# Spreading each second-half h chunk over two quarter visits, and moving VectorE's side work ahead of the weights within each pair

A Trainium2 kernel in raw Bass, reviewed for correctness before it was run.

## The reference

~~~python
import numpy as np
import jax
import jax.numpy as jnp
def _softmax(x, axis=-1):
    return jax.nn.softmax(x, axis=axis)
def _gelu(x):
    return jax.nn.gelu(x, approximate=True)
def _silu(x):
    return jax.nn.silu(x)
def _sigmoid(x):
    return jax.nn.sigmoid(x)
def _layernorm(x, axis=-1, eps=1e-5):
    m = jnp.mean(x, axis=axis, keepdims=True)
    v = jnp.var(x, axis=axis, keepdims=True)
    return (x - m) / jnp.sqrt(v + eps)
def _scatter_add(tgt, idx, src, axis=0):
    return tgt.at[idx].add(src)
def _segment_sum(src, seg, n):
    return jax.ops.segment_sum(src, seg, n)
kernel_name = 'mk_adj_preln_d1_adj_256_915fe2'
def setup_inputs(seed: int = 0):
    np.random.seed(seed)
    _w = jnp.asarray
    def _rec_inputs():
        import jax
        import jax.numpy as jnp
        _gk = jax.random.key(seed)
        x = -0.0005207 + 1.001 * jax.random.normal(jax.random.fold_in(_gk, 1), (8192, 256), jnp.float32)
        _w = (1.0 + jnp.arange(8192, dtype=jnp.float32)) ** -0.5
        _w = _w / _w.mean()
        _pij = jnp.clip(0.00195312 * _w[:, None] * _w[None, :], 0.0, 1.0)
        _a = jax.random.uniform(jax.random.fold_in(_gk, 2), (8192, 8192)) < _pij
        adj = _a.astype(jnp.int32)
        return x, adj
    x, adj = _rec_inputs()
    def _L0_gnn_setup():
        import jax, jax.numpy as jnp
        import numpy as np
        N, D = (8192, 256)
        NEG_BIG = -9000000000000000.0
        key = jax.random.key(seed)
        k1, k2, k3 = jax.random.split(key, 3)
        h = jax.random.normal(k1, (N, D), dtype=jnp.float32)
        adj = jax.random.randint(k2, (N, N), 0, 2, dtype=jnp.int32)
        bound = np.sqrt(6.0 / (2 * D + 1)).astype(np.float32)
        a = jax.random.uniform(k3, (2 * D, 1), dtype=jnp.float32, minval=-bound, maxval=bound)
        return {'h': h, 'adj': adj, 'a': a}
    _L0_gnn_all = _L0_gnn_setup()
    _L0_gnn_in = {k: v for k, v in _L0_gnn_all.items() if k in ('a', )}
    del _L0_gnn_all
    return {
        "x": x,
        "adj": adj,
        "L0_gnn_a": _L0_gnn_in["a"],
    }
def reference(x, adj, L0_gnn_a):
    import jax
    import jax.numpy as jnp
    def _L0_gnn_ref(h, adj, a):
        import jax, jax.numpy as jnp
        import numpy as np
        N, D = (8192, 256)
        NEG_BIG = -9000000000000000.0
        d = h.shape[1]
        h1 = h @ a[:d]
        h2 = h @ a[d:]
        e = jax.nn.leaky_relu(h1 + h2.T, negative_slope=0.01)
        attention = jnp.where(adj > 0, e, NEG_BIG)
        attention = jax.nn.softmax(attention, axis=1)
        return attention @ h
    h = jnp.maximum(_layernorm(x, axis=-1), 0.0)
    x = x + _L0_gnn_ref(h, adj, L0_gnn_a)
    return x
_drawn_inputs = setup_inputs
def setup_inputs(seed=0):
    import zlib
    import numpy as np
    out = dict(_drawn_inputs(seed))
    spreads = {}
    factors = {}
    for name, (base, spread) in spreads.items():
        noise = np.random.default_rng([zlib.crc32(name.encode()), seed]).standard_normal(out[name].shape)
        drawn = base * np.exp(spread * noise) if base else spread * noise
        out[name] = jnp.asarray(drawn.astype(out[name].dtype))
    for name, factor in factors.items():
        out[name] = (out[name] * factor).astype(out[name].dtype)
    return out
~~~

## The kernel before

This version passed the check below.

~~~python
import concourse.bass as bass
from concourse import mybir
from contextlib import ExitStack
from collections import namedtuple
Visit = namedtuple("Visit", "v n0 b c0 full prev pb f pa make made nxt head tail")
def masked_graph_attention(nc, x, adj, a, out):
    f32, f32r, i32, i8 = mybir.dt.float32, mybir.dt.float32r, mybir.dt.int32, mybir.dt.int8
    f8 = mybir.dt.float8e5
    ALU = mybir.AluOpType
    ACT = mybir.ActivationFunctionType
    ds = bass.ds
    P = 128
    N, D = x.shape
    G = 4
    BLK = P * G
    NB = N // BLK
    NT = N // P
    CI, PI = 2, 4
    NTOT = NB * NB // CI
    PAIR = 2 * BLK
    WC = D + 2
    HL, LL = 4, 2
    TAIL = 6
    EPS = 1e-5
    SLOPE = 0.01
    HEADROOM = 35.0
    Q = NB // 4
    SH = NB // 2
    NPART = 3 * SH
    NFIN = 2 * SH
    WIDE = NB // CI
    x_w = x.rearrange("(c p e) d -> c p e d", p=P, e=G)
    x_t = x.rearrange("(b t p) d -> b p t d", p=P, t=G)
    out_t = out.rearrange("(b t p) d -> b p t d", p=P, t=G)
    adj_v = adj.rearrange("(b t p) j -> b p t j", p=P, t=G)
    a_row = a.rearrange("k o -> o k")
    part = nc.dram_tensor("part_sums", (SH, P, G, WC), f32, kind="Internal").ap()
    r_dram = nc.dram_tensor("r_rows", (NB, BLK), f32, kind="Internal").ap()
    r_cols = r_dram.rearrange("c (p e) -> c p e", e=G)
    ctx = ExitStack()
    with ctx:
        def sb(name, shape, dt):
            return ctx.enter_context(nc.sbuf_tensor(name, shape, dt))
        def pb(name, shape, dt):
            return ctx.enter_context(nc.psum_tensor(name, shape, dt))
        def sem(name):
            return ctx.enter_context(nc.semaphore(name))
        h_hi = sb("h_hi", [P, NT, WC], f32r)
        h_lo = sb("h_lo", [P, NT, D], f32r)
        adj_in = sb("adj_in", [P, CI, G, BLK], i32)
        mask8 = sb("mask8", [P, CI, G, BLK], f8)
        x_last = adj_in[:, 0, 0:2, :].rearrange("p u j -> p (u j)").bitcast(f32).rearrange("p (e d) -> p e d", e=G)
        mask_words = mask8[:, :, :, :].rearrange("p c t j -> p (c t j)").bitcast(f32).rearrange(
            "p (c t w) -> p c t w", c=CI, t=G)
        W = sb("W", [P, 2, PAIR], f32)
        w_hi = sb("w_hi", [P, HL, PAIR], f32r)
        w_lo = sb("w_lo", [P, LL, PAIR], f32r)
        r_rep = sb("r_rep", [P, 2, BLK], f32)
        ident = sb("ident", [P, P], f32)
        ones = sb("ones", [P, P], f32)
        xb = sb("xb", [P, G, D], f32)
        xo = sb("xo", [P, G, WC], f32)
        hq = sb("hq", [P, G, D], f32)
        hb = sb("hb", [P, G, D], f32)
        stage = sb("stage", [P, G, WC], f32)
        hsum = sb("hsum", [P, D], f32)
        hmean, hshare = hb[:, 0, :], hb[:, 1, :]
        x_bufs = [xb[:, :, :], xo[:, :, 0:D]]
        h_bufs = [hb[:, :, :], stage[:, :, 0:D]]
        prior = xo[:, :, :]
        r_all = sb("r_all", [P, NT], f32)
        g_all = sb("g_all", [P, NT], f32)
        q4 = sb("q4", [P, CI, G], f32)
        bst = sb("bst", [P, CI, G, 6], f32)
        mv = sb("mv", [P, CI, G, 2], f32)
        rstd = sb("rstd", [P, CI, G], f32)
        nmean = sb("nmean", [P, G], f32)
        shift = sb("shift", [P, CI, G], f32)
        zeros = sb("zeros", [P, G], f32)
        mhalf = sb("mhalf", [P, G], f32)
        h12 = sb("h12", [P, CI, 2, G], f32)
        anorm = sb("anorm", [P, 2], f32)
        nshift = sb("nshift", [P, 2], f32)
        nn = sb("nn", [P, 1], f32)
        dsum = sb("dsum", [P, G], f32)
        eps = sb("eps", [P, G], f32)
        half = sb("half", [P, 2], f32)
        zrow = sb("zrow", [P, G], f32)
        den = sb("den", [P, G], f32)
        rinv = sb("rinv", [P, G], f32)
        acc = pb("acc", [P, G, 512], f32)
        T = pb("T", [P, CI, BLK], f32)
        T8 = T[:, :, :].rearrange("p c w -> p (c w)").bitcast(i8).rearrange("p (c i e) -> p c e i", c=CI, e=G)
        a_ps = pb("a_ps", [P, 2 * D], f32)
        hs_ps = pb("hs_ps", [P, 512], f32)
        hs_acc = hs_ps[:, 0:D]
        r_first = acc[:, G - 1, :]
        s_a = sem("a_loaded")
        s_aps = sem("a_in_psum")
        s_adj = [sem(f"adj_loaded{i}") for i in range(CI)]
        s_x = [sem("x_even_loaded"), sem("x_odd_loaded")]
        s_xres = sem("x_rows_of_block_loaded")
        s_xlast = sem("x_of_last_block_loaded")
        s_tail = sem("last_block_step")
        s_rd = sem("r_stored")
        s_rr = sem("r_rep_loaded")
        s_r0 = sem("r_rep_first_ready")
        s_lay = sem("r_first_laid_out")
        s_const = sem("constants_ready")
        s_pool = sem("pool_step")
        s_mask = sem("mask_ready")
        s_gate = sem("convert_gate")
        s_pgate = sem("scale_gate")
        s_lgate = sem("load_gate")
        s_hq = sem("h_scaled")
        s_vgate = sem("aggregate_gate")
        s_T = sem("mask_transposed")
        s_w = sem("w_ready")
        s_hi = sem("hi_ready")
        s_lo = sem("lo_ready")
        s_used = sem("pair_used")
        s_acc = sem("acc_done")
        s_free = sem("acc_evacuated")
        s_part = sem("part_stored")
        s_prior = sem("prior_part_loaded")
        s_add = sem("prior_part_added")
        s_den = sem("den_step")
        s_rinv = sem("rinv_ready")
        s_fin = sem("finish_step")
        s_y = sem("rows_normalised")
        s_o = sem("out_ready")
        s_out = sem("out_stored")
        s_bn = sem("bn_done")
        s_st = sem("stats_ready")
        s_rs = sem("rstd_ready")
        s_z = sem("normed_tiles")
        s_dot = sem("row_sums_done")
        s_ex = sem("exps_ready")
        s_hsum = sem("h_summed_by_tensor")
        s_hs = sem("h_summed_by_pool")
        s_hm = sem("h_total_ready")
        s_hh = sem("h_hi_ready")
        s_hl = sem("h_lo_ready")
        s_ns = sem("nshift_ready")
        s_mean = sem("h_mean_ready")
        block = ctx.enter_context(nc.Block())
        def run(eng, steps, h_made=None, h_summed=None):
            def visit(V):
                if V.full:
                    steps(V, V.n0, 0, True, False)
                    with eng.Fori(1, WIDE - 1) as it:
                        steps(V, V.n0 + it, it * CI, False, False)
                    steps(V, V.n0 + WIDE - 1, NB - CI, False, True)
                else:
                    steps(V, V.n0, V.c0, True, False)
                    steps(V, V.n0 + 1, V.c0 + CI, False, True)
            def quarter(v, q, prev, make=False, made=False, nxt=None, head=False, turn=False):
                visit(Visit(v=v, n0=2 * v, b=v - SH * q, c0=Q * q, full=False, prev=prev,
                            pb=SH - 1 if turn else v - 1 - SH * q, f=None,
                            pa=v - SH - 1, make=v + 3 if make else None,
                            made=v + 2 if made else None, nxt=v + 1 - SH * q if nxt is None else nxt,
                            head=head, tail=False))
            def finals(m, prev):
                n0 = 2 * NPART + (2 + WIDE) * m
                visit(Visit(v=NPART + 2 * m, n0=n0, b=m, c0=NB - Q, full=False, prev=prev, pb=m + SH - 1, f=2 * m - 1,
                            pa=2 * SH - 1, make=None, made=None, nxt=m + SH,
                            head=False, tail=False))
                tail = isinstance(m, int) and m == SH - 1
                visit(Visit(v=NPART + 2 * m + 1, n0=n0 + 2, b=m + SH, c0=0, full=True, prev="rest", pb=m, f=2 * m,
                            pa=2 * SH + m, make=None, made=None, nxt=None if tail else m + 1,
                            head=False, tail=tail))
            quarter(0, 0, None, head=True)
            quarter(1, 0, "first", make=True)
            with eng.Fori(2, SH - 1) as v:
                quarter(v, 0, "first", make=True, made=True)
            quarter(SH - 1, 0, "first", make=True, made=True, nxt=0)
            quarter(SH, 1, "first", make=True, made=True, turn=True)
            with eng.Fori(SH + 1, NB - 3) as v:
                quarter(v, 1, "added", make=True, made=True)
            quarter(NB - 3, 1, "added", made=True)
            if h_made is not None:
                h_made()
            quarter(NB - 2, 1, "added")
            quarter(NB - 1, 1, "added", nxt=0)
            if h_summed is not None:
                h_summed()
            quarter(2 * SH, 2, "added", turn=True)
            with eng.Fori(2 * SH + 1, NPART - 1) as v:
                quarter(v, 2, "added")
            quarter(NPART - 1, 2, "added", nxt=0)
            finals(0, "added")
            with eng.Fori(1, SH - 1) as m:
                finals(m, "full")
            finals(SH - 1, "full")
        @block.sync
        def _(sp):
            def load_x(c, parity, wait):
                if wait:
                    sp.wait_ge(s_z, G * (c - 1))
                sp.dma_start(x_bufs[parity], x_w[c]).then_inc(s_x[parity], 16)
            def load_more_x(c):
                sp.wait_ge(s_z, G * c)
                sp.sem_inc(s_lgate, 1)
                sp.dma_start(x_bufs[0], x_w[c]).then_inc(s_x[0], 16)
            def load_adj(b, c, n, kc, wait):
                if wait:
                    sp.wait_ge(s_mask, n * CI + kc - 1)
                    sp.sem_inc(s_lgate, 1)
                sp.dma_start(adj_in[:, kc, :, :], adj_v[b, :, :, ds(c * BLK, BLK)]).then_inc(s_adj[kc], 16)
            def load_r(V):
                if V.head:
                    sp.wait_ge(s_aps, 1)
                    sp.wait_ge(s_dot, 2 * G * Q + 2)
                    sp.wait_ge(s_rd, 16 * 2)
                else:
                    sp.wait_ge(s_rd, 16 * (V.nxt + 1))
                    sp.sem_inc(s_lgate, 1)
                    sp.wait_ge(s_w, PI * V.n0)
                    sp.sem_inc(s_lgate, 1)
                    sp.wait_ge(s_rr, 16 * V.v)
                sp.sem_inc(s_lgate, 1)
                sp.dma_start(r_rep[:, (V.v + 1) % 2, :], r_dram[ds(V.nxt, 1), :].partition_broadcast(P)).then_inc(
                    s_rr, 16)
            def steps(V, n, c, first, last):
                if V.head and first:
                    load_x(0, 0, False)
                    sp.dma_start(r_rep[:, 1, :], a_row.partition_broadcast(P)).then_inc(s_a, 16)
                    load_x(1, 1, False)
                for kc in range(CI):
                    if V.head and not first:
                        load_x(c + kc, kc, True)
                    load_adj(V.b, c + kc, n, kc, not (V.head and first))
                    if V.make is not None and first and kc == 0:
                        load_more_x(V.make)
                    if V.nxt is not None and last and kc == (1 if V.head else 0):
                        load_r(V)
            run(sp, steps)
            sp.wait_ge(s_mask, NTOT * CI - 1)
            sp.dma_start(x_last, x_t[NB - 1]).then_inc(s_xlast, 16)
            for t in range(G):
                sp.wait_ge(s_tail, TAIL * (t + 1))
                sp.dma_start(out_t[NB - 1][:, t, :], x_last[:, t, :]).then_inc(s_out, 16)
            sp.wait_ge(s_out, 16 * (NFIN - 1 + G))
        @block.gpsimd
        def _(pool):
            nc.gpsimd.memset(ident[:], 0.0).then_inc(s_pool, 1)
            nc.gpsimd.memset(ones[:], 1.0)
            nc.gpsimd.memset(mhalf[:], -0.5)
            nc.gpsimd.memset(half[:], 0.5)
            nc.gpsimd.memset(eps[:], EPS)
            nc.gpsimd.memset(zeros[:], 0.0)
            nc.gpsimd.memset(hsum[:], 0.0).then_inc(s_hs, 1)
            pool.wait_ge(s_pool, 1)
            nc.gpsimd.affine_select(out=ident[:], in_=ident[:], compare_op=ALU.not_equal, fill=1.0, base=0,
                                    pattern=[[-1, P]], channel_multiplier=1).then_inc(s_const, 1)
            pool.wait_ge(s_const, 1)
            pool.wait_ge(s_dot, 2)
            nc.gpsimd.tensor_tensor(nshift[:], anorm[:], half[:], ALU.pow).then_inc(s_pool, 1)
            pool.wait_ge(s_pool, 2)
            nc.gpsimd.tensor_scalar(anorm[:], nshift[:], -float(D) ** 0.5, HEADROOM,
                                    ALU.mult, ALU.add).then_inc(s_pool, 1)
            pool.wait_ge(s_pool, 3)
            nc.gpsimd.tensor_scalar(nn[:], anorm[:, 0:1], anorm[:, 1:2], 0.0, ALU.min, ALU.min).then_inc(s_ns, 1)
            def norm(c, parity):
                pool.wait_ge(s_st, c + 1)
                if not isinstance(c, int) or c > 1:
                    pool.wait_ge(s_z, G * (c - 1) if isinstance(c, int) and c < Q else G * c)
                nc.gpsimd.tensor_tensor(rstd[:, parity, :], mv[:, parity, :, 1], eps[:], ALU.add).then_inc(s_pool, 1)
                if not isinstance(c, int) or c > 0:
                    pool.wait_ge(s_rs, c)
                nc.gpsimd.tensor_tensor(nmean[:], zeros[:], mv[:, parity, :, 0], ALU.subtract)
                pool.wait_ge(s_pool, 2 * c + 4)
                nc.gpsimd.tensor_tensor(rstd[:, parity, :], rstd[:, parity, :], mhalf[:], ALU.pow).then_inc(s_pool, 1)
                pool.wait_ge(s_pool, 2 * c + 5)
                nc.gpsimd.tensor_tensor(shift[:, parity, :], nmean[:], rstd[:, parity, :], ALU.mult).then_inc(s_rs, 1)
            def scale_h(c, parity):
                h = h_bufs[parity]
                pool.wait_ge(s_z, G * (c + 1))
                pool.wait_ge(s_ex, c + 1)
                if not isinstance(c, int) or c > 0:
                    pool.wait_ge(s_hl, c)
                pool.sem_inc(s_pgate, 1)
                for e in range(G):
                    last = nc.gpsimd.tensor_scalar(hq[:, e, :], h[:, e, :], q4[:, parity, e:e + 1], 1.0,
                                                   ALU.mult, ALU.mult)
                last.then_inc(s_hq, 1)
            def sum_rows(c):
                for e in range(G):
                    pool.wait_ge(s_hs, G * (c - Q) + e + 1)
                    nc.gpsimd.tensor_tensor(hsum[:], hsum[:], hb[:, e, :], ALU.add).then_inc(s_hs, 1)
            def rest_h(c, parity):
                pool.wait_ge(s_hh, c + 1)
                pool.wait_ge(s_hq, c + 1)
                tiles = ds(G * c, G)
                nc.gpsimd.tensor_tensor(h_lo[:, tiles, 0:D], hq[:, :, :], h_hi[:, tiles, 0:D].bitcast(f32),
                                        ALU.subtract)
                nc.gpsimd.tensor_tensor(h_hi[:, tiles, D + 1:WC],
                                        q4[:, parity, :].rearrange("p (e o) -> p e o", o=1),
                                        h_hi[:, tiles, D:D + 1].bitcast(f32), ALU.subtract).then_inc(s_hl, 1)
            def add_prior(V):
                pool.wait_ge(s_prior, 16 * (V.pa + 1))
                pool.wait_ge(s_free, G * V.v)
                nc.gpsimd.tensor_tensor(stage[:, :, :], stage[:, :, :], prior, ALU.add).then_inc(s_add, 1)
            def finish(f, t):
                i = G * f + t
                if t == 0:
                    pool.wait_ge(s_xres, 16 * (f + 1))
                pool.wait_ge(s_y, i + 1)
                nc.gpsimd.tensor_tensor(xb[:, t, :], xb[:, t, :], stage[:, t, 0:D], ALU.add).then_inc(s_fin, 1)
                pool.wait_ge(s_fin, i + 1)
                nc.gpsimd.tensor_tensor(xb[:, t, :], xb[:, t, :], hshare, ALU.add).then_inc(s_o, 1)
            def steps(V, n, c, first, last):
                if V.head and first:
                    norm(0, 0)
                    norm(1, 1)
                    scale_h(0, 0)
                    rest_h(0, 0)
                if V.head:
                    for kc in range(CI):
                        if c + kc + 2 < Q:
                            norm(c + kc + 2, kc)
                        if c + kc + 1 < Q:
                            scale_h(c + kc + 1, (kc + 1) % CI)
                            rest_h(c + kc + 1, (kc + 1) % CI)
                if V.made is not None and first:
                    scale_h(V.made, 0)
                    sum_rows(V.made)
                if V.prev in ("added", "rest") and first:
                    add_prior(V)
                if V.make is not None and first:
                    norm(V.make, 0)
                if V.made is not None and first:
                    rest_h(V.made, 0)
                if V.prev in ("full", "rest") and last:
                    for t in range(G):
                        finish(V.f, t)
            run(pool, steps)
        @block.scalar
        def _(act):
            def h_rows(c, parity, tiles):
                h = h_bufs[parity]
                xs = x_bufs[parity]
                if 0 in tiles:
                    act.wait_ge(s_rs, c + 1)
                    if isinstance(c, int) and c < Q:
                        if c > 1:
                            act.wait_ge(s_hl, c - 1)
                            act.wait_ge(s_hsum, c - 1)
                    else:
                        act.wait_ge(s_hl, c)
                        if isinstance(c, int) and c == Q:
                            act.wait_ge(s_hsum, Q)
                for e in tiles:
                    nc.scalar.activation(h[:, e, :], xs[:, e, :], ACT.Relu, bias=shift[:, parity, e:e + 1],
                                         scale=rstd[:, parity, e:e + 1]).then_inc(s_z, 1)
            def exps(c, parity):
                k = ds(G * c, G)
                act.wait_ge(s_dot, 2 * G * (c + 1) + 2)
                if isinstance(c, int) and c < Q:
                    if c == 0:
                        act.wait_ge(s_ns, 1)
                    if c > 1:
                        act.wait_ge(s_hl, c - 1)
                else:
                    act.wait_ge(s_hl, c)
                nc.scalar.activation(r_all[:, k], h12[:, parity, 0, :], ACT.Exp, bias=nn[:], scale=1.0 - SLOPE)
                nc.scalar.activation(g_all[:, k], h12[:, parity, 1, :], ACT.Exp, bias=nn[:], scale=SLOPE - 1.0)
                nc.scalar.activation(q4[:, parity, :], h12[:, parity, 1, :], ACT.Exp, bias=nn[:]).then_inc(s_ex, 1)
            def store_r(c):
                act.wait_ge(s_ex, c + 1)
                if not isinstance(c, int) or c > 0:
                    act.wait_ge(s_rd, 16 * c)
                act.dma_start(r_cols[c], r_all[:, ds(G * c, G)]).then_inc(s_rd, 16)
            def round_h(c, parity, tiles):
                h = h_bufs[parity]
                if 0 in tiles:
                    act.wait_ge(s_z, G * (c + 1))
                    act.wait_ge(s_ex, c + 1)
                for e in tiles:
                    nc.scalar.activation(h_hi[:, ds(G * c + e, 1), 0:D], h[:, e:e + 1, :], ACT.Copy,
                                         scale=q4[:, parity, e:e + 1])
                if G - 1 in tiles:
                    nc.scalar.activation(h_hi[:, ds(G * c, G), D:D + 1],
                                         q4[:, parity, :].rearrange("p (e o) -> p e o", o=1), ACT.Copy).then_inc(s_hh, 1)
            def convert(n, kc, wait):
                act.wait_ge(s_adj[kc], 16 * (n + 1))
                if wait:
                    act.wait_ge(s_T, n * CI + kc - 1)
                act.sem_inc(s_gate, 1)
                nc.scalar.activation(mask8[:, kc, :, :].rearrange("p t j -> p (t j)"),
                                     adj_in[:, kc, :, :].rearrange("p t j -> p (t j)"),
                                     ACT.Sign, bias=mhalf[:, 0:1], scale=1.0, saturate=False).then_inc(s_mask, 1)
            def round_w(g, k, wait):
                act.wait_ge(s_w, g + 1)
                if wait:
                    act.wait_ge(s_used, g + 1 - HL)
                nc.scalar.activation(w_hi[:, k % HL, :], W[:, k % 2, :], ACT.Relu).then_inc(s_hi, 1)
            def evacuate(V):
                if V.prev in ("first", "added"):
                    if isinstance(V.v, int) and V.v == 1:
                        act.wait_ge(s_hl, Q)
                        act.wait_ge(s_hsum, Q)
                    else:
                        act.wait_ge(s_part, 16 * (V.v - 1))
                elif isinstance(V.f, int) and V.f == 0:
                    act.wait_ge(s_part, 16 * NPART)
                else:
                    act.wait_ge(s_o, G * V.f)
                for t in range(G):
                    if t < G - 1:
                        act.wait_ge(s_acc, (G - 1) * (V.v - 1) + t + 1)
                    else:
                        act.wait_ge(s_used, PI * V.n0)
                    nc.scalar.activation(stage[:, t, :], acc[:, t, 0:WC], ACT.Copy).then_inc(s_free, 1)
            def store_part(V):
                if V.prev == "first":
                    act.wait_ge(s_free, G * V.v)
                    act.dma_start(part[V.pb], stage[:, :, :]).then_inc(s_part, 16)
                else:
                    act.wait_ge(s_add, V.pa + 1)
                    act.dma_start(part[V.pb], stage[:, :, :]).then_inc(s_part, 16)
            def load_prior(V):
                if isinstance(V.pa, int) and V.pa == 0:
                    act.wait_ge(s_z, G * Q)
                else:
                    act.wait_ge(s_add, V.pa)
                act.wait_ge(s_part, 16 * (V.pa + 1))
                act.dma_start(prior, part[V.pb]).then_inc(s_prior, 16)
            def load_x_again(V):
                if isinstance(V.f, int) and V.f == 0:
                    act.wait_ge(s_z, G * NB)
                else:
                    act.wait_ge(s_out, 16 * V.f)
                act.dma_start(xb[:, :, :], x_t[V.pb]).then_inc(s_xres, 16)
            def normalise(f, t):
                i = G * f + t
                if t == 0:
                    act.wait_ge(s_rinv, f + 1)
                if not isinstance(f, int) or i > 0:
                    act.wait_ge(s_o, i)
                nc.scalar.activation(stage[:, t, 0:D], stage[:, t, 0:D], ACT.Copy, scale=rinv[:, t:t + 1])
                nc.scalar.activation(hshare, hmean, ACT.Copy, scale=zrow[:, t:t + 1]).then_inc(s_y, 1)
            def store_out(V):
                act.wait_ge(s_o, G * (V.f + 1))
                act.dma_start(out_t[V.pb], xb[:, :, :]).then_inc(s_out, 16)
            def start_step(V, c, k):
                kc = k // 2
                if k % 2 == 0 and c + 2 < Q:
                    h_rows(c + 2, kc, range(G))
                if k % 2 == 1 and c + 1 < Q:
                    exps(c + 1, (kc + 1) % CI)
                    round_h(c + 1, (kc + 1) % CI, range(G))
                    store_r(c + 1)
            def side_work(V, k):
                if V.made is not None:
                    if k == 0:
                        round_h(V.made, 0, [0, 1])
                    if k == 2:
                        round_h(V.made, 0, [2, 3])
                        store_r(V.made)
                if V.prev is not None:
                    if k == 1:
                        evacuate(V)
                if V.make is not None:
                    if k == 3:
                        h_rows(V.make, 0, [0, 1])
                    if k == 4:
                        h_rows(V.make, 0, [2, 3])
                    if k == 7:
                        exps(V.make, 0)
                if V.prev in ("first", "added") and k == 4:
                    store_part(V)
                if V.prev in ("added", "rest") and k == 0:
                    load_prior(V)
                if V.prev in ("full", "rest"):
                    if k == 2:
                        load_x_again(V)
                    if k == 4:
                        normalise(V.f, 0)
                    if k == 5:
                        normalise(V.f, 1)
                    if k == 6:
                        normalise(V.f, 2)
                        normalise(V.f, 3)
                    if k == 7:
                        store_out(V)
            def steps(V, n, c, first, last):
                if V.head and first:
                    act.wait_ge(s_a, 16)
                    nc.scalar.activation(a_ps[:, :], r_rep[:, 1, :], ACT.Copy).then_inc(s_aps, 1)
                    act.wait_ge(s_const, 1)
                    convert(0, 0, False)
                    h_rows(0, 0, range(G))
                    h_rows(1, 1, range(G))
                    exps(0, 0)
                    act.wait_ge(s_lay, 1)
                    nc.scalar.activation(r_rep[:, 0, :], r_first, ACT.Copy).then_inc(s_r0, 1)
                    round_h(0, 0, range(G))
                    store_r(0)
                for k in range(PI):
                    kc = k // 2
                    if k % 2 == 0 and not (V.tail and last and kc == 1):
                        convert(n + (kc + 1) // CI, (kc + 1) % CI, not (V.head and first and kc == 0))
                    round_w(n * PI + k, k, not (V.head and first))
                    if V.head:
                        start_step(V, c + kc, k)
                    if first:
                        side_work(V, k)
                    if last:
                        side_work(V, PI + k)
            def mean():
                act.wait_ge(s_hm, 1)
                act.wait_ge(s_hl, NB)
                nc.scalar.activation(hmean, hs_acc, ACT.Copy, scale=1.0 / N).then_inc(s_mean, 1)
            run(act, steps, h_summed=mean)
        @block.vector
        def _(dve):
            def stats(c, parity, loaded, tiles):
                xs = x_bufs[parity]
                if 0 in tiles:
                    dve.wait_ge(s_x[parity], 16 * loaded)
                    if not isinstance(c, int) or c > 1:
                        dve.wait_ge(s_rs, c - 1 if isinstance(c, int) and c < Q else c)
                for e in tiles:
                    last = nc.vector.bn_stats(bst[:, parity, e, :], xs[:, e, :])
                if G - 1 in tiles:
                    last.then_inc(s_bn, 1)
                    dve.wait_ge(s_bn, c + 1)
                    dve.sem_inc(s_vgate, 1)
                    for e in range(G):
                        last = nc.vector.bn_aggr(mv[:, parity, e, :], bst[:, parity, e, :])
                    last.then_inc(s_st, 1)
            def scores(c, parity, tiles):
                h = h_bufs[parity]
                early = isinstance(c, int) and c < Q
                out = [r_rep[:, 1, 0:D], r_rep[:, 1, D:2 * D]] if early else [xo[:, 0, 0:D], xo[:, 1, 0:D]]
                if 0 in tiles:
                    if early:
                        if c > 1:
                            dve.wait_ge(s_ex, c - 1)
                    else:
                        dve.wait_ge(s_ex, c)
                for e in tiles:
                    dve.wait_ge(s_z, G * c + e + 1)
                    for j in range(2):
                        dve.wait_ge(s_dot, 2 * G * c + 2 * e + j + 1)
                        nc.vector.scalar_tensor_tensor(out[j], h[:, e, :], 1.0, a_ps[:, j * D:(j + 1) * D],
                                                       ALU.mult, ALU.mult, accum_out=h12[:, parity, j, e:e + 1]
                                                       ).then_inc(s_dot, 1)
            def weights(V, c, c_tot, g, k, wait):
                dve.wait_ge(s_T, c_tot + 1)
                if wait:
                    dve.wait_ge(s_lo, g - 1)
                for u in range(2):
                    e = 2 * (k % 2) + u
                    last = nc.vector.scalar_tensor_tensor(W[:, k % 2, u * BLK:(u + 1) * BLK], r_rep[:, V.v % 2, :],
                                                          g_all[:, ds(G * c + e, 1)], T8[:, k // 2, e, :],
                                                          ALU.max, ALU.mult)
                last.then_inc(s_w, 1)
            def subtract(g, k, wait):
                dve.wait_ge(s_hi, g + 1)
                if wait:
                    dve.wait_ge(s_used, g + 1 - LL)
                nc.vector.scalar_tensor_tensor(w_lo[:, k % LL, :], W[:, k % 2, :], 0.0, w_hi[:, k % HL, :].bitcast(f32),
                                               ALU.max, ALU.subtract).then_inc(s_lo, 1)
            def denominators(V):
                if V.prev == "rest":
                    dve.wait_ge(s_add, V.pa + 1)
                else:
                    dve.wait_ge(s_free, G * V.v)
                f = V.f
                if not isinstance(f, int) or f > 0:
                    dve.wait_ge(s_y, G * f)
                nc.vector.tensor_tensor(dsum[:], stage[:, :, D], stage[:, :, D + 1], ALU.add).then_inc(s_den, 1)
                dve.wait_ge(s_den, 3 * f + 1)
                nc.vector.tensor_scalar(zrow[:], dsum[:], 0.0, None, ALU.is_equal).then_inc(s_den, 1)
                dve.wait_ge(s_den, 3 * f + 2)
                nc.vector.tensor_tensor(den[:], zrow[:], dsum[:], ALU.add).then_inc(s_den, 1)
                dve.wait_ge(s_den, 3 * f + 3)
                nc.vector.reciprocal(rinv[:], den[:]).then_inc(s_rinv, 1)
            dve.wait_ge(s_a, 16)
            for j in range(2):
                nc.vector.scalar_tensor_tensor(stage[:, j, 0:D], r_rep[:, 1, j * D:(j + 1) * D], 1.0,
                                               r_rep[:, 1, j * D:(j + 1) * D], ALU.mult, ALU.mult,
                                               accum_out=anorm[:, j:j + 1]).then_inc(s_dot, 1)
            stats(0, 0, 1, range(G))
            stats(1, 1, 1, range(G))
            dve.wait_ge(s_aps, 1)
            scores(0, 0, range(G))
            dve.wait_ge(s_r0, 1)
            def side_work(V, k):
                if V.make is not None:
                    if k == 1:
                        stats(V.make, 0, V.make - 1, [0, 1])
                    if k == 2:
                        stats(V.make, 0, V.make - 1, [2, 3])
                    if k >= 4:
                        scores(V.make, 0, [k - 4])
                if V.prev in ("full", "rest") and k == 4:
                    denominators(V)
            def steps(V, n, c, first, last):
                if first and not V.head:
                    dve.wait_ge(s_rr, 16 * V.v)
                for k in range(PI):
                    kc = k // 2
                    g = n * PI + k
                    if V.head:
                        m = c + kc
                        dve.wait_ge(s_ex, m + 1)
                        weights(V, m, n * CI + kc, g, k, not (first and k < 2))
                        if k % 2 == 0 and m + 2 < Q:
                            stats(m + 2, kc, m // 2 + 2, range(G))
                        if m + 1 < Q:
                            scores(m + 1, (kc + 1) % CI, [0, 1] if k % 2 == 0 else [2, 3])
                        subtract(g, k, not (first and k < LL))
                    else:
                        if not (isinstance(V.v, int) and V.v == 1 and first and k < 2):
                            subtract(g - 2, (k + 2) % 4, True)
                        weights(V, c + kc, n * CI + kc, g, k, True)
                    if first:
                        side_work(V, k)
                    if last:
                        side_work(V, PI + k)
            run(dve, steps)
            for k in range(2, 4):
                subtract(NTOT * PI - 4 + k, k, True)
            dve.wait_ge(s_xlast, 16)
            dve.wait_ge(s_mean, 1)
            dve.wait_ge(s_y, G * (NFIN - 1))
            for t in range(G):
                if t < G - 1:
                    dve.wait_ge(s_acc, (G - 1) * (NPART + NFIN - 1) + t + 1)
                else:
                    dve.wait_ge(s_used, NTOT * PI)
                col = slice(t, t + 1)
                nc.vector.tensor_scalar(dsum[:, col], acc[:, t, D:D + 1], acc[:, t, D + 1:WC], None,
                                        ALU.add).then_inc(s_tail, 1)
                dve.wait_ge(s_tail, TAIL * t + 1)
                nc.vector.tensor_scalar(zrow[:, col], dsum[:, col], 0.0, None, ALU.is_equal).then_inc(s_tail, 1)
                dve.wait_ge(s_tail, TAIL * t + 2)
                nc.vector.tensor_tensor(den[:, col], zrow[:, col], dsum[:, col], ALU.add).then_inc(s_tail, 1)
                nc.vector.scalar_tensor_tensor(x_last[:, t, :], hmean, zrow[:, col], x_last[:, t, :],
                                               ALU.mult, ALU.add).then_inc(s_tail, 1)
                dve.wait_ge(s_tail, TAIL * t + 4)
                nc.vector.reciprocal(rinv[:, col], den[:, col]).then_inc(s_tail, 1)
                dve.wait_ge(s_tail, TAIL * t + 5)
                nc.vector.scalar_tensor_tensor(x_last[:, t, :], acc[:, t, 0:D], rinv[:, col], x_last[:, t, :],
                                               ALU.mult, ALU.add).then_inc(s_tail, 1)
        @block.tensor
        def _(pe):
            pe.wait_ge(s_const, 1)
            def transpose_mask(n, kc, wait):
                g = n * CI + kc
                pe.wait_ge(s_mask, g + 1)
                if wait:
                    pe.wait_ge(s_w, 2 * (g - 1))
                for t in range(G):
                    last = nc.tensor.transpose(T[:, kc, t * P:(t + 1) * P], mask_words[:, kc, t, :], ident[:])
                last.then_inc(s_T, 1)
            def lay_out_first_r():
                pe.wait_ge(s_ex, 1)
                cells = r_first.rearrange("p (q e) -> p e q", e=G)
                for e in range(G):
                    last = nc.tensor.transpose(cells[:, e, :], r_all[:, e:e + 1].to_broadcast([P, P]), ident[:])
                last.then_inc(s_lay, 1)
            def sum_h(c, parity):
                h = h_bufs[parity]
                pe.wait_ge(s_z, G * (c + 1))
                for e in range(G):
                    last = nc.tensor.matmul(hs_acc, ones[:], h[:, e, :], start=c == 0 and e == 0,
                                            stop=False, skip_group_check=True)
                last.then_inc(s_hsum, 1)
            def add_row_sums():
                pe.wait_ge(s_hs, G * (NB - Q) + 1)
                nc.tensor.matmul(hs_acc, ones[:], hsum[:], start=False, stop=True,
                                 skip_group_check=True).then_inc(s_hm, 1)
            def products(V, c, g, k, start, stop):
                pe.wait_ge(s_hi, g + 1)
                pe.wait_ge(s_lo, g + 1)
                for t in range(G):
                    if start and not V.head:
                        pe.wait_ge(s_free, G * (V.v - 1) + t + 1)
                    for u in range(2):
                        tile = G * c + 2 * (k % 2) + u
                        cols = slice(u * BLK + t * P, u * BLK + (t + 1) * P)
                        rhs_hi = h_hi[:, ds(tile, 1), :].rearrange("p o w -> p (o w)")
                        rhs_lo = h_lo[:, ds(tile, 1), :].rearrange("p o w -> p (o w)")
                        nc.tensor.matmul(acc[:, t, 0:WC], w_hi[:, k % HL, cols], rhs_hi,
                                         start=start and u == 0, stop=False)
                        nc.tensor.matmul(acc[:, t, 0:D], w_hi[:, k % HL, cols], rhs_lo, start=False, stop=False)
                        last = nc.tensor.matmul(acc[:, t, 0:WC], w_lo[:, k % LL, cols], rhs_hi,
                                                start=False, stop=stop and u == 1)
                    if stop and t < G - 1:
                        last.then_inc(s_acc, 1)
                last.then_inc(s_used, 1)
            def steps(V, n, c, first, last):
                if V.head and first:
                    transpose_mask(0, 0, False)
                    lay_out_first_r()
                    sum_h(0, 0)
                    transpose_mask(0, 1, False)
                    sum_h(1, 1)
                if first and not V.head and not V.full:
                    pe.wait_ge(s_hl, V.c0 + Q)
                for k in range(PI):
                    kc = k // 2
                    if V.head:
                        pe.wait_ge(s_hl, c + kc + 1)
                    products(V, c + kc, n * PI + k, k, first and k == 0, last and k == PI - 1)
                    if k % 2 == 0 and not (V.tail and last):
                        transpose_mask(n + 1, kc, True)
                    if V.head and k % 2 == 1 and c + kc + 2 < Q:
                        sum_h(c + kc + 2, kc)
            run(pe, steps, h_made=add_row_sums)
_INS = ['x', 'adj', 'L0_gnn_a']
def kernel(**inputs):
    import numpy as _np
    import concourse.bacc as _bacc
    from concourse import mybir as _mybir
    from concourse.bass_utils import run_bass_kernel_spmd as _run
    nc = _bacc.Bacc("TRN2", target_bir_lowering=False, num_devices=1)
    arrays, args = {}, []
    for name in _INS:
        v = _np.ascontiguousarray(inputs[name])
        arrays[f"in_{name}_dram"] = v
        args.append(nc.dram_tensor(f"in_{name}_dram", v.shape, _mybir.dt.from_np(v.dtype), kind="ExternalInput").ap())
    shape = inputs["x"].shape
    args.append(nc.dram_tensor("out_dram", shape, _mybir.dt.from_np(_np.dtype("float32")), kind="ExternalOutput").ap())
    masked_graph_attention(nc, *args)
    r = _run(nc, [arrays], core_ids=[0])
    return r.results[0]["out_dram"]
~~~

## The change

The change thins out the production of h chunks 8 to 15. An "early" visit loads x, takes the statistics and normalises; a "late" visit computes the row scores and exponentials. Chunks 4 to 7 are still made in one "whole" visit each, because the row blocks of the first quarter need them soon. VectorE also runs its side work before the weights of the same pair, so that ScalarE and GpSimd receive their inputs earlier.

~~~diff
--- before.py
+++ after.py
@@ -1,9 +1,9 @@
 import concourse.bass as bass
 from concourse import mybir
 from contextlib import ExitStack
 from collections import namedtuple
-Visit = namedtuple("Visit", "v n0 b c0 full prev pb f pa make made nxt head tail")
+Visit = namedtuple("Visit", "v n0 b c0 full prev pb f pa make phase made nxt head tail")
 def masked_graph_attention(nc, x, adj, a, out):
     f32, f32r, i32, i8 = mybir.dt.float32, mybir.dt.float32r, mybir.dt.int32, mybir.dt.int8
     f8 = mybir.dt.float8e5
     ALU = mybir.AluOpType
@@ -153,42 +153,44 @@
                     steps(V, V.n0 + WIDE - 1, NB - CI, False, True)
                 else:
                     steps(V, V.n0, V.c0, True, False)
                     steps(V, V.n0 + 1, V.c0 + CI, False, True)
-            def quarter(v, q, prev, make=False, made=False, nxt=None, head=False, turn=False):
+            def quarter(v, q, prev, make=None, phase=None, made=None, nxt=None, head=False, turn=False):
                 visit(Visit(v=v, n0=2 * v, b=v - SH * q, c0=Q * q, full=False, prev=prev,
                             pb=SH - 1 if turn else v - 1 - SH * q, f=None,
-                            pa=v - SH - 1, make=v + 3 if make else None,
-                            made=v + 2 if made else None, nxt=v + 1 - SH * q if nxt is None else nxt,
+                            pa=v - SH - 1, make=make, phase=phase, made=made,
+                            nxt=v + 1 - SH * q if nxt is None else nxt,
                             head=head, tail=False))
             def finals(m, prev):
                 n0 = 2 * NPART + (2 + WIDE) * m
                 visit(Visit(v=NPART + 2 * m, n0=n0, b=m, c0=NB - Q, full=False, prev=prev, pb=m + SH - 1, f=2 * m - 1,
-                            pa=2 * SH - 1, make=None, made=None, nxt=m + SH,
+                            pa=2 * SH - 1, make=None, phase=None, made=None, nxt=m + SH,
                             head=False, tail=False))
                 tail = isinstance(m, int) and m == SH - 1
                 visit(Visit(v=NPART + 2 * m + 1, n0=n0 + 2, b=m + SH, c0=0, full=True, prev="rest", pb=m, f=2 * m,
-                            pa=2 * SH + m, make=None, made=None, nxt=None if tail else m + 1,
+                            pa=2 * SH + m, make=None, phase=None, made=None, nxt=None if tail else m + 1,
                             head=False, tail=tail))
+            def two(j, q1, q2, prev1, prev2, nxt=None):
+                quarter(5 + 2 * j, q1, prev1, make=SH + j, phase="early", made=SH - 1 + j, nxt=nxt)
+                quarter(6 + 2 * j, q2, prev2, make=SH + j, phase="late", turn=q2 != q1)
             quarter(0, 0, None, head=True)
-            quarter(1, 0, "first", make=True)
-            with eng.Fori(2, SH - 1) as v:
-                quarter(v, 0, "first", make=True, made=True)
-            quarter(SH - 1, 0, "first", make=True, made=True, nxt=0)
-            quarter(SH, 1, "first", make=True, made=True, turn=True)
-            with eng.Fori(SH + 1, NB - 3) as v:
-                quarter(v, 1, "added", make=True, made=True)
-            quarter(NB - 3, 1, "added", made=True)
+            quarter(1, 0, "first", make=Q, phase="whole")
+            with eng.Fori(2, 5) as v:
+                quarter(v, 0, "first", make=v + 3, phase="whole", made=v + 2)
+            two(0, 0, 0, "first", "first")
+            two(1, 0, 1, "first", "first", nxt=0)
+            with eng.Fori(2, 5) as j:
+                two(j, 1, 1, "added", "added")
+            two(5, 1, 2, "added", "added", nxt=0)
+            with eng.Fori(6, 8) as j:
+                two(j, 2, 2, "added", "added")
+            quarter(21, 2, "added", made=NB - 1)
             if h_made is not None:
                 h_made()
-            quarter(NB - 2, 1, "added")
-            quarter(NB - 1, 1, "added", nxt=0)
+            quarter(22, 2, "added")
+            quarter(23, 2, "added", nxt=0)
             if h_summed is not None:
                 h_summed()
-            quarter(2 * SH, 2, "added", turn=True)
-            with eng.Fori(2 * SH + 1, NPART - 1) as v:
-                quarter(v, 2, "added")
-            quarter(NPART - 1, 2, "added", nxt=0)
             finals(0, "added")
             with eng.Fori(1, SH - 1) as m:
                 finals(m, "full")
             finals(SH - 1, "full")
@@ -229,9 +231,9 @@
                 for kc in range(CI):
                     if V.head and not first:
                         load_x(c + kc, kc, True)
                     load_adj(V.b, c + kc, n, kc, not (V.head and first))
-                    if V.make is not None and first and kc == 0:
+                    if V.phase in ("early", "whole") and first and kc == 0:
                         load_more_x(V.make)
                     if V.nxt is not None and last and kc == (1 if V.head else 0):
                         load_r(V)
             run(sp, steps)
@@ -326,9 +328,9 @@
                     scale_h(V.made, 0)
                     sum_rows(V.made)
                 if V.prev in ("added", "rest") and first:
                     add_prior(V)
-                if V.make is not None and first:
+                if V.phase in ("early", "whole") and first:
                     norm(V.make, 0)
                 if V.made is not None and first:
                     rest_h(V.made, 0)
                 if V.prev in ("full", "rest") and last:
@@ -460,15 +462,20 @@
                         store_r(V.made)
                 if V.prev is not None:
                     if k == 1:
                         evacuate(V)
-                if V.make is not None:
+                if V.phase == "whole":
                     if k == 3:
                         h_rows(V.make, 0, [0, 1])
                     if k == 4:
                         h_rows(V.make, 0, [2, 3])
+                if V.phase == "early":
+                    if k == 6:
+                        h_rows(V.make, 0, [0, 1])
                     if k == 7:
-                        exps(V.make, 0)
+                        h_rows(V.make, 0, [2, 3])
+                if V.phase in ("whole", "late") and k == 7:
+                    exps(V.make, 0)
                 if V.prev in ("first", "added") and k == 4:
                     store_part(V)
                 if V.prev in ("added", "rest") and k == 0:
                     load_prior(V)
@@ -588,15 +595,21 @@
             dve.wait_ge(s_aps, 1)
             scores(0, 0, range(G))
             dve.wait_ge(s_r0, 1)
             def side_work(V, k):
-                if V.make is not None:
+                if V.phase == "whole":
                     if k == 1:
                         stats(V.make, 0, V.make - 1, [0, 1])
                     if k == 2:
                         stats(V.make, 0, V.make - 1, [2, 3])
                     if k >= 4:
                         scores(V.make, 0, [k - 4])
+                if V.phase == "early" and 1 <= k <= 4:
+                    stats(V.make, 0, V.make - 1, [k - 1])
+                if V.phase == "late" and k >= 4:
+                    if k == 4 and V.prev == "added":
+                        dve.wait_ge(s_add, V.pa + 1)
+                    scores(V.make, 0, [k - 4])
                 if V.prev in ("full", "rest") and k == 4:
                     denominators(V)
             def steps(V, n, c, first, last):
                 if first and not V.head:
@@ -615,13 +628,13 @@
                         subtract(g, k, not (first and k < LL))
                     else:
                         if not (isinstance(V.v, int) and V.v == 1 and first and k < 2):
                             subtract(g - 2, (k + 2) % 4, True)
+                        if first:
+                            side_work(V, k)
+                        if last:
+                            side_work(V, PI + k)
                         weights(V, c + kc, n * CI + kc, g, k, True)
-                    if first:
-                        side_work(V, k)
-                    if last:
-                        side_work(V, PI + k)
             run(dve, steps)
             for k in range(2, 4):
                 subtract(NTOT * PI - 4 + k, k, True)
             dve.wait_ge(s_xlast, 16)
~~~

## The check

The check is the build for the chip, then a run in the instruction-level simulator with its race detector on. The run must end, and the outputs must be finite and agree with the reference within bounds. The ways it can end:

A. it passes
B. a data race: two accesses to the same memory (SBUF, PSUM or DRAM) that nothing orders, a PSUM bank conflict among them
C. a semaphore race: a wait that different increments can meet, or an increment or clear that is not ordered with a wait and can change what the wait sees
D. deadlock or hang: instructions wait on each other for ever, whether the build finds the cycle, the simulator stops, or the run times out
E. NaN or inf turns up in an output or on the way
F. wrong values: finite, but they differ from the reference by more than the check allows
G. a read of memory that was never written or still holds another tile's data, or an access out of bounds
H. the build refuses the kernel: no space, an operand or instruction that the hardware rules do not allow, or a check of the builder such as low-precision accumulation
I. the chip stops the program with an error

## The review, before the run

**Schedule.** `make` runs 4 at v=1, 5–7 at v=2–4, then 8 to 15 on the early/late pairs starting at v=5,7,…,19. `made` is 4–6 at v=2–4, then 7 to 15 at v=5,7,…,21. Every chunk occurs once and in order, so the counts built on `c` (`s_pool` 2c+4, `s_rs`, `s_hl`, `s_hs`, `s_x` at 16·(make−1)) still hold.

**Chunk readiness.** `pe.wait_ge(s_hl, V.c0 + Q)` asks for 8 at v=8, 12 at v=16 and 16 at v=24. Chunks 7, 11 and 15 finish at v=5, 13 and 21. `load_r` at v=6 needs block 7, which `store_r(7)` writes at v=5. Across the turns, `nxt`, `pb` and `b` come out right: v=7 has nxt 0, v=8 has pb 7 and b 0, v=15 has nxt 0, v=16 has pb 7 and b 0. In the j loops `pb` is 2j−4 for j=2..4 and 2j−12 for j=6,7, with the late visit one higher, all inside 0..7.

**xo, the riskiest buffer.** It holds both the prior partial sums and the scratch output of `scores`. Previously `norm(V.make)` followed `add_prior(V)` on GpSimd in the same visit, so `s_rs` and `s_z` ordered `scores` behind the read. A late visit has no norm. The replacement is `dve.wait_ge(s_add, V.pa + 1)` at k=4, which is v−8, exactly the count that this visit's `add_prior` reaches (1 at v=9). Late visits 6 and 8 have prev "first" and load no prior. In the other direction, ScalarE issues the next `load_prior` after `exps` at k=7, which waits for all of the chunk's `s_dot`. It also waits `s_add >= V.pa`. Closed.

**hb, q4, rstd, shift.** `h_rows(c)` at early k=6 waits `s_hl >= c`. `rest_h(c-1)` raises that after `scale_h` and `sum_rows` in the same visit. `exps(c)` also waits `s_hl >= c` before rewriting q4. `norm(c)` waits `s_z >= G*c`. The x reload into xb waits `s_z >= G*c`, and `stats` for that chunk came before through `s_st` and `s_rs`.

**Deadlock from the new VectorE order.** ScalarE's side work at k follows `round_w(g)`, which needs `weights(g)`. VectorE's side work at k may therefore depend only on ScalarE's side work at k−1 or earlier.
- Whole visit: scores of tile 0 at k=4 and tile 1 at k=5 need `h_rows` from k=3; tiles 2 and 3 at k=6 and 7 need it from k=4.
- Late visit: `h_rows` was in the previous visit; `s_add` needs `load_prior` at k=0 and `evacuate` at k=1. That evacuation needs the last product of the previous visit, whose `subtract` VectorE issues at k=1 before its side work.
- Early visit: stats at k=1–4 need only the x load and `s_rs >= c`. GpSimd's norm then unblocks, and `h_rows` waits until k=6.
- Finals: `denominators` at k=4 needs `evacuate` at k=1 or `add_prior`, and `s_y` from the previous visit.

No cycle found. GpSimd holds `rest_h(made)` behind the norm until stats finish at k=4, but nothing before k=6 waits on it.

**W and T.** `subtract(g-2)` still precedes `weights(g)`, which waits `s_lo >= g-1`. The transpose's wait on `s_w` is unchanged. Moving side work between them touches neither buffer.

**Sum of h.** `add_row_sums` after v=21 needs `s_hs` 49, reached by `sum_rows(15)` at v=21. `mean` after v=23 waits `s_hl >= 16` before overwriting hb. Its first reader is `normalise` at v=25, with many cross-engine round trips between.

**Build.** `5 + 2 * j` and its multiples have the same affine form as the existing `NPART + 2 * m`. The larger loop body uses more register values, but `finals` is of similar size. PSUM and SBUF allocation are unchanged, and so is the arithmetic.

Least trust: the `s_add` wait that protects xo in late visits, followed by the reordered VectorE loop.

A 0.87, B 0.04, C 0.01, D 0.04, E 0.005, F 0.015, G 0.005, H 0.01, I 0.005
Forecast: A

## The result

The version passed the check. It also gave the right result on a Trainium2 chip.

## An earlier try

An earlier version of this change failed with a data race:

~~~text
RaceCondition: Single-core race (core 0)
WRITE(xo) without proper synchronization with prior op WRITE(xo) which is DVE instruction #414, but this WRITE is only synchronized with DVE instructions through #412. The current op is SDMA packets on HWDGE queue of Activation (qActDynamicHW) engines 0,1,2,3,4,5,6,7,8,9,10,11,12,13,14,15 (#20 on engine 0).
Prior Instruction I-5067 : DVE TensorScalarPtr wait:S[row_sums_done]>=R[DVE_tmp_5064] out=[dt.float32@xo_set+258:[[1032, 128], [1, 256]], dt.float32@h12_set+4:[[16, 128], [1, 1]]] in=[dt.float32@hb_set:[[1024, 128], [1, 256]], 1, dt.float32@a_ps_set+256:[[512, 128], [1, 256]]] op0=AluOpType.mult reverse0=False op1=AluOpType.mult reverse1=False apply_transpose=False is_tensor_scalar_addr=False is_scalar_tensor_tensor=True is_tensor_tensor_scan=False negate_second_output=False  update:S[row_sums_done]++1
[cut]
~~~

From that version to this one:

~~~diff
--- before.py
+++ after.py
@@ -537,7 +537,7 @@
                     for e in range(G):
                         last = nc.vector.bn_aggr(mv[:, parity, e, :], bst[:, parity, e, :])
                     last.then_inc(s_st, 1)
-            def scores(c, parity, tiles, halves=(0, 1)):
+            def scores(c, parity, tiles):
                 h = h_bufs[parity]
                 early = isinstance(c, int) and c < Q
                 out = [r_rep[:, 1, 0:D], r_rep[:, 1, D:2 * D]] if early else [xo[:, 0, 0:D], xo[:, 1, 0:D]]
@@ -549,7 +549,7 @@
                         dve.wait_ge(s_ex, c)
                 for e in tiles:
                     dve.wait_ge(s_z, G * c + e + 1)
-                    for j in halves:
+                    for j in range(2):
                         dve.wait_ge(s_dot, 2 * G * c + 2 * e + j + 1)
                         nc.vector.scalar_tensor_tensor(out[j], h[:, e, :], 1.0, a_ps[:, j * D:(j + 1) * D],
                                                        ALU.mult, ALU.mult, accum_out=h12[:, parity, j, e:e + 1]
@@ -605,8 +605,10 @@
                         scores(V.make, 0, [k - 4])
                 if V.phase == "early" and 1 <= k <= 4:
                     stats(V.make, 0, V.make - 1, [k - 1])
-                if V.phase == "late":
-                    scores(V.make, 0, [k // 2], [k % 2])
+                if V.phase == "late" and k >= 4:
+                    if k == 4 and V.prev == "added":
+                        dve.wait_ge(s_add, V.pa + 1)
+                    scores(V.make, 0, [k - 4])
                 if V.prev in ("full", "rest") and k == 4:
                     denominators(V)
             def steps(V, n, c, first, last):
~~~

## Which parts matter

Each of these was run through the same check:

- the change without its part at lines 599 to 623 (from `if V.prev in ("full", "rest") and k == 4:`) of the kernel before: deadlocked ("DeadlockException: Deadlock detected! / simulate(): machine quiescent with 5 timeline(s) still parked — deadlock: /   core 0 I-1197: parked on SemWait { wait: SyncWait { sync_type: semaphore, id: 138, ant_name: Some("stats_ready"), wait_mode: sem_ge_imm, wait_value: Some(9), wait_reg: None }, receive_overhead_ns: 8 }")

## Why

**The shared buffer xo decides most of it.** xo holds the prior partial sums (`prior = xo[:, :, :]`) and is also the scratch output of `scores` for chunks 4 to 15; the late visits compute those of chunks 8 to 15.

The earlier try ran `scores(V.make, 0, [k // 2], [k % 2])` at every k of a late visit, with no wait on `s_add`. The checker reported a DMA of the Activation queue writing xo, unordered with a VectorE write. That write's operands identify it:
- `xo_set+258` is `xo[:, 1, 0:D]`, because WC is 258, so j is 1.
- `h12_set+4` is parity 0, j=1, e=0. In that try this pair ran at k=1.

ScalarE's `load_prior` sits at k=0, behind `round_w`, which waits for the `s_w` of the weights of pair k=0. The next VectorE instructions are the `subtract` at k=1 and then this score. That fits "only synchronized with DVE instructions through #412" and the clash with #414. The message does not name the visit.

**What orders xo now.**
- Load and read before scores: the load raises `s_prior`. `add_prior` waits for it, reads xo and raises `s_add`. VectorE then waits `dve.wait_ge(s_add, V.pa + 1)` at k=4. The first late visit with prev "added" is v=10, where pa=1 and the wait asks for 2.
- Scores before the next load: `exps` at k=7 waits `s_dot` for all eight scores of the chunk, and the next visit's `load_prior` follows it on ScalarE.
- Late visits 6 and 8 load no prior, so the guard `V.prev == "added"` skips them correctly.

The later k and the wait arrived together, so no run separates them. By the code, k ≥ 4 alone would not order the DMA's landing or GpSimd's read against the scores at k=4 to 6 (not run).

**The new VectorE order does not close a cycle.** Side work at k now precedes `weights` of pair k. ScalarE's side work at k follows `round_w` of that pair. The `s_add` wait at k=4 needs `evacuate`, which ScalarE reaches at k=1. The last wait of `evacuate`, on `s_used`, needs the previous visit's final `w_lo`. VectorE issues that in `subtract(g - 2, ...)` at k=1. All of this precedes k=4.

Placed at k=0, the same wait would deadlock. VectorE's wait would stand before its weights of k=1, and ScalarE's `evacuate` stands after the `round_w` that needs those weights (not run).

**The two phases must supply every chunk.** With the changes of lines 599 to 623 left out, VectorE has no early or late branch. Only chunks 0 to 7 raise `s_st`, which stops at 8.

The parked wait on `stats_ready` for 9 is `pool.wait_ge(s_st, c + 1)` in `norm(8)`, the only function that waits on `s_st`. At v=5 GpSimd reaches it after `sum_rows(7)` and before `rest_h(7)`. The increment it needs belongs to `stats(8)` at k=1 to 4 of v=5, which that version never issues. So an increment is missing, and this is not a cycle.

**Data kept between early and late.** hb is written at early k=6 and 7 and read by `scores` at late k=4 to 7, and again in the next visit by `round_h`, `scale_h` and `sum_rows`. The next `h_rows` waits `s_hl >= c`, and `rest_h` of the previous chunk raises that count in program order after `scale_h` and `sum_rows`. Chunks 7, 11 and 15 finish at v=5, 13 and 21, ahead of the TensorE waits at v=8, 16 and 24.

**Not settled.** The run with a part left out removed the phase branches and the reordering together. It does not show whether the reordering is needed, nor what either one gains in time.

## On a chip

This version also gave the right result on a Trainium2 chip, so nothing is left open for that run. One right run does not exercise every timing of the DMA into xo; the code orders the load's landing before GpSimd's read by waiting for the load's semaphore in `add_prior`, in line with the Trainium skill's page "DMA: Bandwidth & Descriptors", where only the full increment means that the data has landed. How other timings would behave on the chip is shown by no run.

## The review in hindsight

The forecast was right. The deciding step was to see that the old ordering of xo had run through `norm` in the same visit: "A late visit has no norm. The replacement is `dve.wait_ge(s_add, V.pa + 1)` at k=4". The review checked both directions, and the earlier try's race was on exactly this buffer, between `load_prior` and `scores`. Naming that wait as the place of least trust fits this evidence.

The deadlock check also used the right rule, that VectorE's side work at k may depend only on ScalarE's side work at k−1 or earlier. It traced the `s_add` wait back through `evacuate` to `subtract`.

Two small flaws remain. The example "(1 at v=9)" gives the right count for an early visit, which does not execute the wait; the first late visit with it is v=10 and asks for 2. The reading of `hmean` was closed with "many cross-engine round trips between", which is distance and not a line of code.

## What to carry to other kernels

When work is split over two trips, look for buffers whose ordering came from a step that now stays behind in the other trip, and name the wait that replaces it in both directions. Here xo lost its order through `norm`, and the try without a replacement wait raced. Then place every new wait in each engine's code order and check that its producers come earlier, and count that each phase still issues every increment: leaving out VectorE's share left `s_st` one short of 9 and parked the kernel.
